# Attention hi/lo operand staging: two-part DRAM layout for Q and K rows, rearranged strip loads, a longer score lead, and different filler matmuls in the last turn

A Trainium2 kernel in raw Bass, reviewed for correctness before it was run.

## The reference

~~~python
import numpy as np
import jax
import jax.numpy as jnp
def _softmax(x, axis=-1):
    return jax.nn.softmax(x, axis=axis)
def _gelu(x):
    return jax.nn.gelu(x, approximate=True)
def _silu(x):
    return jax.nn.silu(x)
def _sigmoid(x):
    return jax.nn.sigmoid(x)
def _layernorm(x, axis=-1, eps=1e-05):
    m = jnp.mean(x, axis=axis, keepdims=True)
    v = jnp.var(x, axis=axis, keepdims=True)
    return (x - m) / jnp.sqrt(v + eps)
def _scatter_add(tgt, idx, src, axis=0):
    return tgt.at[idx].add(src)
def _segment_sum(src, seg, n):
    return jax.ops.segment_sum(src, seg, n)
kernel_name = 'mk_prb_d1_jaxref_r8_ab6775'
def setup_inputs(seed: int=0):
    np.random.seed(seed)
    _w = jnp.asarray
    def _L0_attn_setup():
        import jax, jax.numpy as jnp
        import numpy as np
        NUM_HEADS = 16
        PAD_ID = 0.0
        key = jax.random.key(seed)
        ks = jax.random.split(key, 9)
        B, T, C = (2, 256, 128)
        x = jax.random.normal(ks[0], (B, T, C), dtype=jnp.float32)
        lim = (6.0 / (C + C)) ** 0.5
        def w(k):
            return jax.random.uniform(k, (C, C), dtype=jnp.float32, minval=-lim, maxval=lim)
        def b(k):
            return jax.random.uniform(k, (C,), dtype=jnp.float32)
        return {'x': x, 'wq_w': w(ks[1]), 'wq_b': b(ks[2]), 'wk_w': w(ks[3]), 'wk_b': b(ks[4]), 'wv_w': w(ks[5]), 'wv_b': b(ks[6]), 'wo_w': w(ks[7]), 'wo_b': b(ks[8])}
    _L0_attn_in = _L0_attn_setup()
    def _L0_ffn_setup():
        import jax, jax.numpy as jnp
        import numpy as np
        N_EXP = 8
        TOP_K = 2
        CAPACITY_FACTOR = 1.25
        key = jax.random.key(seed)
        ks = jax.random.split(key, 5)
        B, T, D = (4, 128, 128)
        H = 4 * D
        E = N_EXP
        x = jax.random.normal(ks[0], (B, T, D), jnp.float32)
        gate_w = jax.random.normal(ks[1], (D, E), jnp.float32) * 0.02
        c_fc = jax.random.normal(ks[2], (E, D, H), jnp.float32) * 0.02
        fc_bias = jnp.zeros((E, 1, H), jnp.float32)
        c_proj = jax.random.normal(ks[3], (E, H, D), jnp.float32) * 0.02
        proj_bias = jnp.zeros((E, 1, D), jnp.float32)
        return dict(x=x, gate_w=gate_w, c_fc=c_fc, fc_bias=fc_bias, c_proj=c_proj, proj_bias=proj_bias)
    _L0_ffn_in = _L0_ffn_setup()
    _d = {'L0_attn_x': _L0_attn_in['x'], 'L0_attn_wq_w': _L0_attn_in['wq_w'], 'L0_attn_wq_b': _L0_attn_in['wq_b'], 'L0_attn_wk_w': _L0_attn_in['wk_w'], 'L0_attn_wk_b': _L0_attn_in['wk_b'], 'L0_attn_wv_w': _L0_attn_in['wv_w'], 'L0_attn_wv_b': _L0_attn_in['wv_b'], 'L0_attn_wo_w': _L0_attn_in['wo_w'], 'L0_attn_wo_b': _L0_attn_in['wo_b'], 'L0_ffn_gate_w': _L0_ffn_in['gate_w'], 'L0_ffn_c_fc': _L0_ffn_in['c_fc'], 'L0_ffn_fc_bias': _L0_ffn_in['fc_bias'], 'L0_ffn_c_proj': _L0_ffn_in['c_proj'], 'L0_ffn_proj_bias': _L0_ffn_in['proj_bias']}
    _x0 = _d['L0_attn_x']
    _d['L0_attn_x'] = jax.random.normal(jax.random.fold_in(jax.random.key(seed), 1), (8, 512, 128), dtype=_x0.dtype)
    del _x0
    return _d
def reference(L0_attn_x, L0_attn_wq_w, L0_attn_wq_b, L0_attn_wk_w, L0_attn_wk_b, L0_attn_wv_w, L0_attn_wv_b, L0_attn_wo_w, L0_attn_wo_b, L0_ffn_gate_w, L0_ffn_c_fc, L0_ffn_fc_bias, L0_ffn_c_proj, L0_ffn_proj_bias):
    def _L0_attn_ref(x, wq_w, wq_b, wk_w, wk_b, wv_w, wv_b, wo_w, wo_b):
        import jax, jax.numpy as jnp
        import numpy as np
        NUM_HEADS = 16
        PAD_ID = 0.0
        B, T, C = x.shape
        H = NUM_HEADS
        Dh = C // H
        scale = Dh ** (-0.5)
        q = (x @ wq_w.T + wq_b).reshape(B, T, H, Dh)
        k = (x @ wk_w.T + wk_b).reshape(B, T, H, Dh)
        v = (x @ wv_w.T + wv_b).reshape(B, T, H, Dh)
        scores = jnp.einsum('bthd,bshd->bhts', q, k) * scale
        key_mask = (x[:, :, 0] != PAD_ID)[:, None, None, :]
        scores = jnp.where(key_mask, scores, -jnp.inf)
        attn = jax.nn.softmax(scores, axis=-1)
        out = jnp.einsum('bhts,bshd->bthd', attn, v).reshape(B, T, C)
        return out @ wo_w.T + wo_b
    def _L0_ffn_ref(x, gate_w, c_fc, fc_bias, c_proj, proj_bias):
        import jax, jax.numpy as jnp
        import numpy as np
        N_EXP = 8
        TOP_K = 2
        CAPACITY_FACTOR = 1.25
        B, T, D = x.shape
        n = B * T
        E, k = (N_EXP, TOP_K)
        cap = int(CAPACITY_FACTOR * n * k / E)
        xt = x.reshape(n, D)
        logits = xt @ gate_w
        top_logits, top_idx = jax.lax.top_k(logits, k)
        masked = jnp.full_like(logits, -jnp.inf)
        masked = masked.at[jnp.arange(n)[:, None], top_idx].set(top_logits)
        router_probs = jax.nn.softmax(masked, axis=-1)
        exp_mask = jax.nn.one_hot(top_idx, E, dtype=jnp.int32)
        exp_mask = jnp.transpose(exp_mask, (1, 0, 2))
        exp_rank = jnp.cumsum(exp_mask.reshape(k * n, E), axis=0) - 1
        exp_rank = exp_rank.reshape(k, n, E)
        exp_mask = exp_mask * (exp_rank < cap).astype(jnp.int32)
        used_capacity = jnp.sum(exp_mask, axis=(0, 1))
        exp_rank = jnp.sum(exp_mask * exp_rank, axis=-1)
        exp_weights = exp_mask.astype(x.dtype) * router_probs[None]
        rank_oh = jax.nn.one_hot(exp_rank, cap, dtype=x.dtype)
        cb_weight = jnp.einsum('kne,knc->nec', exp_weights, rank_oh)
        sec_mask = (cb_weight != 0).astype(x.dtype)
        exp_batches = jnp.einsum('nec,nd->ecd', sec_mask, xt)
        h = jnp.einsum('ecd,edh->ech', exp_batches, c_fc) + fc_bias
        h = jax.nn.gelu(h, approximate=False)
        exp_out = jnp.einsum('ech,ehd->ecd', h, c_proj) + proj_bias
        out = jnp.einsum('nec,ecd->nd', cb_weight, exp_out)
        return out.reshape(B, T, D)
    x = L0_attn_x
    xn = _layernorm(x, axis=-1)
    x = x + _L0_attn_ref(xn, L0_attn_wq_w, L0_attn_wq_b, L0_attn_wk_w, L0_attn_wk_b, L0_attn_wv_w, L0_attn_wv_b, L0_attn_wo_w, L0_attn_wo_b) + _L0_ffn_ref(xn, L0_ffn_gate_w, L0_ffn_c_fc, L0_ffn_fc_bias, L0_ffn_c_proj, L0_ffn_proj_bias)
    return x
_drawn_inputs = setup_inputs
def setup_inputs(seed=0):
    import zlib
    import numpy as np
    out = dict(_drawn_inputs(seed))
    spreads = {'L0_ffn_fc_bias': (0.0, 0.625), 'L0_ffn_proj_bias': (0.0, 0.1)}
    factors = {'L0_attn_wk_b': 8.0}
    for name, (base, spread) in spreads.items():
        noise = np.random.default_rng([zlib.crc32(name.encode()), seed]).standard_normal(out[name].shape)
        drawn = base * np.exp(spread * noise) if base else spread * noise
        out[name] = jnp.asarray(drawn.astype(out[name].dtype))
    for name, factor in factors.items():
        out[name] = (out[name] * factor).astype(out[name].dtype)
    return out
~~~

## The kernel before

This version passed the check below.

Parts that the change does not touch are left out, as marked.

~~~python
from contextlib import ExitStack
import concourse.bass as bass
from concourse import mybir
from concourse.alu_op_type import AluOpType as ALU
F32 = mybir.dt.float32
F32R = mybir.dt.float32r
I32 = mybir.dt.int32
ACT = mybir.ActivationFunctionType
AX = mybir.AxisListType
P = 128
B, T, C = 8, 512, 128
H, DH = 16, 8
E, TOPK = 8, 2
HID = 4 * C
N = B * T
CAP = int(1.25 * N * TOPK / E)
SLOTS = E * CAP
NT = N // P
TT = T // P
HC = HID // P
ST = CAP // P
SCALE = float(DH) ** -0.5
EPS = 1e-5
MASKED = -float(2 ** 100)
UH = 8
UNITS = H // UH
GROUPS = 2 * TT
GB = UNITS * GROUPS
LEAD = 7
HALVES = 2 * UNITS
QUAD = 4
STRIP = P // QUAD
ROW_MASK = 3 * DH
ROW_MAX = ROW_MASK + 1
NR_MAX, NR_EXP = ROW_MASK + 1, ROW_MASK + 3
HI, LO = (1, 0), (0, 1)
BIGSLOT = 4.0 * SLOTS
CH = [(0, 512), (512, 512), (1024, 256)]
NCH = len(CH)
KN = TOPK * NT
EXPERTS_AFTER = 3
COMBINED_BY_POOL = 4
N_CONST, N_LATER = 8, 3
WR_DMAS, LOAD_DMAS, MAX_DMAS = 4, 8, 4
ZERO_DMAS = 10
D_FIRST = (LEAD + 4) * 2
D_TURN = GB * 2 + 3
D_EXPERTS_FROM = D_FIRST + EXPERTS_AFTER * D_TURN + D_TURN
GROUPS_BEFORE = (EXPERTS_AFTER + 1) * GB + 4
COMBINED_AT = {GROUPS_BEFORE + 13 + 7 * b: b for b in range(COMBINED_BY_POOL, B - 1)}
class Count:
    def __init__(self, since=0):
        self.count, self.since = 0, since
    def step(self, k=1):
        self.count += k
        self.since += k
    def value(self, k=0):
        return self.count + k
def x_filled(b, g):
    n = b * GB + g
    experts_before = E * HC * NCH if n >= GROUPS_BEFORE else 0
    attn_turned = (n - 2) // GB if n >= 2 else 0
    return 1 + 4 * (n + 1) + (n + 3) // 4 + attn_turned + experts_before
def maxima_taken(m):
    return x_filled(0, 4 * (m - 1)) + 1 if m else 1
BETWEEN = [("rows", 0), ("rows", 1), ("results", 0), ("rows", 2), ("results", 1), ("results", 2)]
D_EXPERT = len(BETWEEN)
def rows_item(e, c):
    return D_EXPERTS_FROM + (NCH + (e - 1) * D_EXPERT + BETWEEN.index(("rows", c)) if e else c)
def results_end(e):
    return D_EXPERTS_FROM + NCH + (e + 1) * D_EXPERT - (NCH if e == E - 1 else 0)
def build(nc, x, wq, wk, wv, gate, wo, bq, bk, bv, bo, c_fc, fcb, c_proj, pjb, ident_d, prefix_d, keys_d, tail_d, out):
    with ExitStack() as ctx:
        def sb(name, shape, dt=F32):
            return ctx.enter_context(nc.sbuf_tensor(name, shape, dt))
        def ps(name, shape=(P, 512)):
            return ctx.enter_context(nc.psum_tensor(name, list(shape), F32))
        def sem(name):
            return ctx.enter_context(nc.semaphore(name))
        q_rows = nc.dram_tensor("q_rows", [B, H, ROW_MASK, T], F32, kind="Internal").ap()
        k_rows = nc.dram_tensor("k_rows", [B, H, ROW_MAX, T], F32, kind="Internal").ap()
        slot_x = nc.dram_tensor("slot_x", [SLOTS, C], F32, kind="Internal").ap()
        slot_y = nc.dram_tensor("slot_y", [SLOTS, C], F32, kind="Internal").ap()
        ident = sb("ident", [P, P])
        prefix = sb("prefix", [P, P])
        prefix_r = sb("prefix_r", [P, P], F32R)
        ones_r = sb("ones_r", [P, P], F32R)
        ones = sb("ones", [P, P])
        keys = sb("keys", [P, 2 * E])
        wq_s, wk_s, wo_s = sb("wq_s", [C, C]), sb("wk_s", [C, C]), sb("wo_s", [C, C])
        wvg_s = sb("wvg_s", [C, C + E])
        bq_s, bk_s = sb("bq_s", [C, 1]), sb("bk_s", [C, 1])
        bv_s, bo_s = sb("bv_s", [P, C]), sb("bo_s", [P, C])
        acc = sb("acc", [P, NT, C])
        xn_all = sb("xn_all", [P, NT, C])
        v_all = sb("v_all", [P, NT, C])
        K = [sb(f"K{u}", [P, 2, T], F32R) for u in range(UNITS)]
        Q = [sb(f"Q{u}", [P, 2, T], F32R) for u in range(UNITS)]
        probs = sb("probs", [P, 8, T])
# ... lines 100 to 116 left out
        hid_f = hid[:, :, :].rearrange("p a b -> p (a b)")
        parts = {(w, q): hid_f[:, (2 * w + q) * 2 * T:(2 * w + q + 1) * 2 * T].rearrange("p (s t) -> p s t", s=2)
                 for w in range(2) for q in range(2)}
        xT = [ye[:, TT * q:TT * (q + 1), :].rearrange("p n c -> p (n c)") for q in range(2)]
# ... lines 121 to 128 left out
        rstd = [sb(f"rstd{q}", [P, TT]) for q in range(2)]
        mrow = [sb(f"mrow{q}", [1, T], F32R) for q in range(2)]
        logit = sb("logit", [P, NT, E])
        top = sb("top", [P, TOPK, NT])
# ... lines 133 to 202 left out
        def rows(t, b, k=0, n=TT):
            return t[:, bass.ds(b * TT + k, n), :]
        def wait(eng, s, value):
            if value > 0:
# ... lines 207 to 218 left out
        def _(sp):
            def load_x(b):
                sp.dma_start(rows(acc, b), rows(x_v, b)).then_inc(s_xin[b], 16)
            load_x(0)
            sp.dma_start(ident[:], ident_d).then_inc(s_ident, 16)
            load_x(1)
            for t, src in ((wq_s, wq), (bq_s, bq), (wk_s, wk), (bk_s, bk)):
                sp.dma_start(t[:], src).then_inc(s_const, 16)
            sp.dma_start(wvg_s[:, 0:C], wv).then_inc(s_const, 16)
            sp.dma_start(wvg_s[:, C:C + E], gate).then_inc(s_const, 16)
            sp.dma_start(bv_s[:], bv.to_broadcast([P, C])).then_inc(s_const, 16)
            sp.dma_start(bo_s[:], bo.to_broadcast([P, C])).then_inc(s_const, 16)
            for b in range(2, B):
                load_x(b)
            for t, src in ((prefix, prefix_d), (keys, keys_d), (wo_s, wo)):
                sp.dma_start(t[:], src).then_inc(s_later, 16)
            def write_stacks(b, q):
                sp.wait_ge(s_lo, b * 2 + 2)
                for w, stack in ((0, q_rows), (1, k_rows)):
                    three = stack[b, :, 0:ROW_MASK, :].rearrange("h (c r) t -> h c (r t)", r=3)
                    sp.dma_start(three[:, :, 0:2 * T], parts[w, q].rearrange("p s t -> p (s t)")).then_inc(s_wr[b], 16)
                    sp.dma_start(three[:, :, 2 * T:3 * T], parts[w, q][:, HI[w], :]).then_inc(s_wr[b], 16)
            def load_quad(b, u, q):
                h0 = u * UH + QUAD * q
                if u == 0 and q == 0:
                    sp.wait_ge(s_wr[b], WR_DMAS * 16)
                    sp.wait_ge(s_wm[b % 2], b // 2 * 16 + 16)
                for h in range(QUAD):
                    for tile, stack, n in ((Q[u], q_rows, ROW_MASK), (K[u], k_rows, ROW_MAX)):
                        sp.dma_start(tile[STRIP * h:STRIP * h + n, q, :].bitcast(F32), stack[b, h0 + h]
                                     ).then_inc(s_load[u][q], 16)
            def max_rows(u, q, m):
                sp.wait_ge(s_xd, maxima_taken(m))
                for h in range(QUAD):
                    at = STRIP * h + ROW_MAX
                    sp.dma_start(Q[u][at:at + 2, q, :].bitcast(F32), nmT[q][2 * h:2 * h + 2, :].bitcast(F32)
                                 ).then_inc(s_nq[q], 16)
            for b in range(3):
                write_stacks(b, b % 2)
            sp.wait_ge(s_ones, 2 * UNITS)
            load_quad(0, 0, 0)
            for b in range(3, 6):
                write_stacks(b, b % 2)
            load_quad(0, 0, 1)
            for b in range(6, B):
                write_stacks(b, b % 2)
                load_quad(0, 1, b % 2)
            for q in range(2):
                max_rows(0, q, q)
            def load_rows(e):
                sp.dma_start(xe[:], slot_x_v[e]).then_inc(s_xe, 16)
            def load_expert(e):
# ... lines 271 to 273 left out
                sp.dma_start(fcb_s[q][:], fcb[e]).then_inc(s_w[q], 16)
                sp.dma_start(pjb_s[q][:], pjb[e].to_broadcast([P, C])).then_inc(s_w[q], 16)
            def experts():
                for q in range(2):
# ... lines 278 to 326 left out
                put_out(b)
            sp.wait_ge(s_out, B * 16)
        @block.gpsimd
        def _(pool):
            for tile in (*Q, *K):
                nc.gpsimd.memset(tile[:].bitcast(F32), 1.0).then_inc(s_ones, 1)
            pool.wait_ge(s_const, N_CONST * 16)
            pool.wait_ge(s_later, N_LATER * 16)
            nc.gpsimd.memset(ones_r[:].bitcast(F32), 1.0)
            nc.gpsimd.tensor_copy(prefix_r[:], prefix[:]).then_inc(s_prefix, 1)
            def front(b, q):
                pool.wait_ge(s_xn, b + 1)
                pool.wait_ge(s_xT, b + 1)
                wait(pool, s_wm[q], b // 2 * 16)
                if b > 0:
                    add_bv(b - 1)
                nc.gpsimd.tensor_scalar(mrow[q][:], xT[q][0:1, :], 0.0, MASKED, ALU.is_equal, ALU.mult).then_inc(s_mask, 1)
                pool.wait_ge(s_mask, b + 1)
                pool.dma_start(k_rows[bass.ds(b, 1), :, ROW_MASK, :], mrow[q][:, None, :].bitcast(F32).to_broadcast([1, H, T])
                               ).then_inc(s_wm[q], 16)
            def add_bv(b):
                pool.wait_ge(s_ve, b * 2 + 2)
                nc.gpsimd.tensor_tensor(rows(v_all, b), rows(v_all, b), bv_s[:, None, :].to_broadcast([P, TT, C]), ALU.add)
            each_batch(front)
            add_bv(B - 1)
            for n in range(2):
                nc.gpsimd.memset(v_aug[n][:], 0.0).then_inc(s_fill, 1)
                pool.wait_ge(s_fill, 1 + 3 * n)
                for q in range(2):
                    va = v_aug[n][:].rearrange("p j (u r) c -> p (j u) r c", u=UNITS)
                    nc.gpsimd.memset(va[:, :, 4 * q:4 * q + 4, 16 + q], 1.0).then_inc(s_fill, 1)
            steps = [0]
            def link(ins):
                ins.then_inc(s_slots, 1)
                steps[0] += 1
                pool.wait_ge(s_slots, steps[0])
            pool.wait_ge(s_ranks, 1)
            pool.wait_ge(s_scan, 1)
            flat = [t.rearrange("p n e -> p (n e)") for t in (scan[:], total[:], rank[:], hot[:].bitcast(F32))]
            link(nc.gpsimd.tensor_tensor(flat[0], flat[0], flat[1], ALU.subtract))
            link(nc.gpsimd.tensor_tensor(flat[2], flat[0], flat[2], ALU.add))
            nc.gpsimd.tensor_tensor(scan[:], hot[:].bitcast(F32), keys[:, None, E:2 * E].to_broadcast([P, KN, E]), ALU.mult)
            link(nc.gpsimd.tensor_tensor(flat[2], flat[2], flat[3], ALU.mult))
            for half in (4, 2, 1):
                nc.gpsimd.tensor_tensor(rank[:, :, 0:half], rank[:, :, 0:half], rank[:, :, half:2 * half], ALU.add)
                link(nc.gpsimd.tensor_tensor(scan[:, :, 0:half], scan[:, :, 0:half], scan[:, :, half:2 * half], ALU.add))
            r_at, r_base = rank[:, :, 0], scan[:, :, 0]
            link(nc.gpsimd.tensor_scalar(keep[:], r_at, float(CAP), None, ALU.is_lt))
            link(nc.gpsimd.tensor_tensor(slot_f[:], r_at, keep[:], ALU.mult))
            link(nc.gpsimd.tensor_tensor(slot_f[:], slot_f[:], r_base, ALU.add))
            nc.gpsimd.tensor_copy(get_i[:], slot_f[:])
            link(nc.gpsimd.tensor_scalar(put_f[:], keep[:], -BIGSLOT, BIGSLOT, ALU.mult, ALU.add))
            link(nc.gpsimd.tensor_tensor(put_f[:], put_f[:], slot_f[:], ALU.add))
            pool.wait_ge(s_prob, 1)
            nc.gpsimd.tensor_tensor(wgt[:], prob[:], keep[:], ALU.mult)
            link(nc.gpsimd.tensor_copy(put_i[:], put_f[:]))
            for b in range(B):
                pool.wait_ge(s_wr[b], WR_DMAS * 16)
            per = SLOTS * C // P // ZERO_DMAS
            nc.gpsimd.memset(hid_f[:, 0:per], 0.0).then_inc(s_fill, 1)
            pool.wait_ge(s_fill, 7)
            for h in range(ZERO_DMAS):
                pool.dma_start(slot_x.rearrange("(p h r) c -> h p (r c)", p=P, h=ZERO_DMAS)[h], hid_f[:, 0:per]
                               ).then_inc(s_zero[h % 2], 16)
                wait(pool, s_zero[1 - h % 2], (h + 1) // 2 * 16)
            pool.wait_ge(s_xn, B)
            pool.wait_ge(s_zero[(ZERO_DMAS - 1) % 2], ZERO_DMAS // 2 * 16)
            for k in range(TOPK):
                for n in range(NT):
                    col = k * NT + n
                    wait(pool, s_put[col % 2], col // 2 * 16)
                    pool.indirect_dma_start(slot_x, bass.IndirectOffsetOnAxis(ap=put_i[:, col:col + 1], axis=0),
                                            xn_all[:, n, :], None, bounds_check=SLOTS - 1, oob_is_err=False
                                            ).then_inc(s_put[col % 2], 16)
                    if col < 2 * B and col % 2 == 1:
                        b = col // 2
                        nc.gpsimd.tensor_tensor(rows(acc, b), rows(acc, b), bo_s[:, None, :].to_broadcast([P, TT, C]),
                                                ALU.add).then_inc(s_bo, 1)
            for e in range(E):
                q = e % 2
                pool.wait_ge(s_w[q], e // 2 * 64 + 64)
                wide = "p (h c) -> p h c"
                nc.gpsimd.tensor_tensor(wfc_parts[q][0][:].rearrange(wide, c=P), wfc[q][:].rearrange(wide, c=P),
                                        ones[:, None, :].to_broadcast([P, HC, P]), ALU.mult).then_inc(s_split, 1)
                pool.wait_ge(s_split, e * 2 + 1)
                nc.gpsimd.tensor_tensor(wfc_parts[q][1][:], wfc[q][:], wfc_parts[q][0][:].bitcast(F32), ALU.subtract
                                        ).then_inc(s_split, 1)
            def combine(b):
                for q in range(2):
                    pool.wait_ge(s_get[b][q], TOPK * TT // 2 * 16)
                got = xn_all[:, b * TOPK * TT:(b + 1) * TOPK * TT, :].rearrange("p (k n) c -> p k n c", k=TOPK)
                weights = wgt[:].rearrange("p (k n) -> p k n", k=TOPK)[:, :, b * TT:(b + 1) * TT]
                for k in range(TOPK):
                    last = nc.gpsimd.tensor_tensor(got[:, k], got[:, k],
                                                   weights[:, k, :, None].to_broadcast([P, TT, C]), ALU.mult)
                link(last)
                link(nc.gpsimd.tensor_tensor(rows(acc, b), rows(acc, b), got[:, 0], ALU.add))
                nc.gpsimd.tensor_tensor(rows(acc, b), rows(acc, b), got[:, 1], ALU.add).then_inc(s_comb_p, 1)
            pool.wait_ge(s_slot, E * 16 + 16)
            for b in range(B):
                for k in range(TOPK):
                    for n in range(TT):
                        col = k * NT + b * TT + n
                        if k * TT + n >= 2:
                            pool.wait_ge(s_get[b][n % 2], (k * TT + n) // 2 * 16)
                        elif b > 0:
                            pool.wait_ge(s_get[b - 1][n % 2], TOPK * TT // 2 * 16)
                        pool.indirect_dma_start(gathered(b, k * TT + n), None, slot_y,
                                                bass.IndirectOffsetOnAxis(ap=get_i[:, col:col + 1], axis=0),
                                                bounds_check=SLOTS - 1, oob_is_err=False).then_inc(s_get[b][n % 2], 16)
                        if 0 < b <= COMBINED_BY_POOL and (k, n) == (0, 2):
                            combine(b - 1)
        @block.scalar
        def _(act):
            def high(b, q):
                if b > 1:
                    act.wait_ge(s_wr[b - 2], WR_DMAS * 16)
                for w, bias in ((0, bq_s), (1, bk_s)):
                    act.wait_ge(s_qk, b * 2 + w + 1)
                    nc.scalar.activation(parts[w, q][:, HI[w], :].bitcast(F32R), bQK[w][:], ACT.Identity, bias=bias[:]
                                         ).then_inc(s_hi, 1)
            def values(b):
                for h in range(2):
                    act.wait_ge(s_vg, b * 2 + h + 1)
                    pv = bD[h][:, 0, 0:2 * (C + E)].rearrange("p (n c) -> p n c", n=2)
                    nc.scalar.copy(rows(v_all, b, 2 * h, 2), pv[:, :, 0:C])
                    nc.scalar.copy(rows(logit, b, 2 * h, 2), pv[:, :, C:C + E]).then_inc(s_ve, 1)
            def front(b, q):
                act.wait_ge(s_var, b + 1)
                if b == 0:
                    act.wait_ge(s_eps, 1)
                nc.scalar.activation(std[q][:], mv[q][:, :, 1], ACT.Sqrt, bias=eps[:]).then_inc(s_std, 1)
                if b > 0:
                    high(b - 1, 1 - q)
                    values(b - 1)
                act.wait_ge(s_tp, b + 1)
                wait(act, s_vg, (b - 1) * 2)
                wait(act, s_mask, b - 1)
# ... lines 465 to 480 left out
            def maxima(m, q):
                wait(act, s_nq[q], m // 2 * (MAX_DMAS * 16))
                taken(nc.scalar.copy(nmT[q][:], next_x()[0:8, :]))
            def group(b, g, last=False, first=False):
# ... lines 485 to 513 left out
            def experts():
                for e in range(E):
# ... lines 516 to 520 left out
                    for hc in range(HC):
                        for c, (c0, w) in enumerate(CH):
                            taken(nc.scalar.activation(hid[:, hc, c0:c0 + w], next_x()[:, 0:w], ACT.Gelu,
                                                       bias=fcb_s[q][:, hc:hc + 1]))
            fill_v(0)
            maxima(0, 0)
            for g in range(4):
                group(0, g, first=True)
            def turn(b, with_experts, last):
                for g in range(4, GB):
# ... lines 531 to 539 left out
            each_turn(turn)
        @block.vector
        def _(dve):
            chain = [0]
# ... lines 544 to 547 left out
            F = 2
            def moments(b, q):
                dve.wait_ge(s_xin[b], 16)
                for k in range(TT):
                    last = nc.vector.bn_stats(stats[q][:, k, :], rows(acc, b, k, 1).rearrange("p n c -> p (n c)"))
                last.then_inc(s_chain, 1)
                dve.wait_ge(s_chain, b * F + 1 if b == 0 else b * F)
                for k in range(TT):
                    last = nc.vector.bn_aggr(mv[q][:, k, :], stats[q][:, k, :])
                last.then_inc(s_var, 1)
            def norm(b, q):
                dve.wait_ge(s_std, b + 1)
                nc.vector.reciprocal(rstd[q][:], std[q][:]).then_inc(s_chain, 1)
                dve.wait_ge(s_chain, (b + 1) * F if b == B - 1 else (b + 1) * F + 1)
                for k in range(TT):
                    last = nc.vector.tensor_scalar(rows(xn_all, b, k, 1).rearrange("p n c -> p (n c)"),
                                                   rows(acc, b, k, 1).rearrange("p n c -> p (n c)"),
                                                   mv[q][:, k, 0:1], rstd[q][:, k:k + 1], ALU.subtract, ALU.mult)
                last.then_inc(s_xn, 1)
            def late(b, q):
                for w, bias in ((0, bq_s), (1, bk_s)):
                    dve.wait_ge(s_hi, b * 2 + w + 1)
                    nc.vector.scalar_tensor_tensor(out=parts[w, q][:, LO[w], :].bitcast(F32R), in0=bQK[w][:], scalar=bias[:],
                                                   in1=parts[w, q][:, HI[w], :], op0=ALU.add, op1=ALU.subtract).then_inc(s_lo, 1)
            def front(b, q):
                if b < B - 1:
                    moments(b + 1, 1 - q)
                norm(b, q)
                if b > 0:
                    late(b - 1, 1 - q)
            nc.vector.memset(eps[:], EPS).then_inc(s_eps, 1)
            nc.vector.memset(ones[:], 1.0).then_inc(s_slot, 16)
            moments(0, 0)
            each_batch(front)
            late(B - 1, 1)
            chain[0] = B * F
            dve.wait_ge(s_later, N_LATER * 16)
            lg = logit[:]
            hot_k = hot[:].rearrange("p (k n) e -> p k n e", k=TOPK)
            wide = [P, NT, E]
            dve.wait_ge(s_ve, 2 * B)
            for k in range(TOPK):
                link(nc.vector.tensor_reduce(top[:, k, :], lg, AX.X, ALU.max))
                link(nc.vector.tensor_tensor(r_eq[:], lg, top[:, k, :, None].to_broadcast(wide), ALU.is_equal))
                link(nc.vector.tensor_tensor(r_key[:], r_eq[:], keys[:, None, 0:E].to_broadcast(wide), ALU.mult))
                link(nc.vector.tensor_reduce(kmax[:], r_key[:], AX.X, ALU.max))
                ins = nc.vector.tensor_tensor(hot_k[:, k], r_key[:], kmax[:, :, None].to_broadcast(wide), ALU.is_equal)
                if k == TOPK - 1:
                    ins.then_inc(s_hot, 1)
                else:
                    link(ins)
                    link(nc.vector.scalar_tensor_tensor(out=lg, in0=hot_k[:, k].bitcast(F32), scalar=MASKED, in1=lg, op0=ALU.mult,
                                                        op1=ALU.add))
            nc.vector.tensor_tensor(gap[:], top[:, 1, :], top[:, 0, :], ALU.subtract).then_inc(s_gap, 1)
            d = Count()
            own = Count()
# ... lines 604 to 612 left out
            def scores_max(s):
                q, k = (s // TT) % 2, s % TT
                for pair in range(2):
                    take()
                    nc.vector.tensor_reduce(nmax[q][:, k, 2 * pair:2 * pair + 2], bank()[:], AX.X, ALU.max, negate=True
                                            ).then_inc(s_dd, 1)
                    d.step()
                if k == TT - 1:
                    dve.wait_ge(s_dd, d.value())
                    chained(nc.vector.tensor_copy(nmhl[q][:, :, :, 0], nmax[q][:]))
                    nc.vector.tensor_tensor(nmhl[q][:, :, :, 1], nmax[q][:], nmhl[q][:, :, :, 0].bitcast(F32), ALU.subtract
                                            ).then_inc(s_nm, 1)
            def normalise(u):
# ... lines 626 to 641 left out
            def experts():
                def rows_in(e, c):
                    c0, w = CH[c]
                    dve.wait_ge(s_xhi, e * NCH + c + 1)
                    nc.vector.tensor_tensor(xeT[1][:, c0:c0 + w], bank()[:, 0, 0:w], xeT[0][:, c0:c0 + w].bitcast(F32),
                                        ALU.subtract).then_inc(s_dd, 1)
                    d.step()
                def results(e, c):
# ... lines 650 to 654 left out
                    nc.vector.tensor_tensor(ye[:, k0:k0 + nk, :], bank()[:, 0, 0:w].rearrange("p (k c) -> p k c", c=C),
                                            pjb_s[e % 2][:, None, :].to_broadcast([P, nk, C]), ALU.add).then_inc(s_dd, 1)
                    d.step()
                for c in range(NCH):
# ... lines 659 to 694 left out
            chained(nc.vector.reciprocal(prob[:, 0:NT], kmax[:]))
            nc.vector.tensor_tensor(prob[:, NT:KN], prob[:, 0:NT], gap[:], ALU.mult).then_inc(s_prob, 1)
            dve.wait_ge(s_ranks, 1)
            for e in range(E):
# ... lines 699 to 717 left out
            each_turn(turn)
        @block.tensor
        def _(pe):
            def products(b, q):
                pe.wait_ge(s_xT, b + 1)
                pe.wait_ge(s_const, N_CONST * 16)
                for w, weights in ((0, wq_s), (1, wk_s)):
                    wait(pe, s_lo, b * 2 - 1 + w)
                    nc.tensor.matmul(bQK[w][:], weights[:], xT[q], start=True, stop=True).then_inc(s_qk, 1)
                for h in range(2):
                    wait(pe, s_ve, b * 2 - 1 + h)
                    for n in range(2):
                        k = 2 * h + n
                        last = nc.tensor.matmul(bD[h][:, 0, n * (C + E):(n + 1) * (C + E)], xT[q][:, k * P:(k + 1) * P], wvg_s[:],
                                                start=True, stop=True)
                    last.then_inc(s_vg, 1)
            def front(b, q):
# ... lines 735 to 738 left out
                for k in range(TT):
                    last = nc.tensor.transpose(bX[q][:, k * P:(k + 1) * P], rows(xn_all, b, k, 1).rearrange("p n c -> p (n c)"),
                                               ident[:])
                last.then_inc(s_tp, 1)
# ... lines 743 to 745 left out
            d = Count()
            hot_f = hot[:].rearrange("p n e -> p (n e)")
            def free():
                wait(pe, s_dd, d.value(-1))
                return bD[d.value() % 2]
            def done(ins):
                ins.then_inc(s_d, 1)
                d.step()
            def strip(tile, q, h, rows_used, cols=slice(0, T)):
                return tile[STRIP * h:STRIP * h + rows_used, q, cols]
            x = Count()
            def next_x():
                wait(pe, s_xd, x.value(-2))
                return bX[x.value() % 3]
            def filled(ins):
                ins.then_inc(s_x, 1)
                x.step()
            def scores_for_max(b, u, s, pair):
                q, k = s // TT, s % TT
                if k == 0 and pair == 0:
                    pe.wait_ge(s_load[u][q], b * (LOAD_DMAS * 16) + LOAD_DMAS * 16)
                to = free()
                for n in range(2):
                    h = 2 * pair + n
                    rows_used = slice(STRIP * h, STRIP * h + NR_MAX)
                    last = nc.tensor.matmul(to[:, n, :], Q[u][rows_used, q, k * P:(k + 1) * P], K[u][rows_used, q, :],
                                            start=True, stop=True)
                done(last)
            def maxima(m, q):
                pe.wait_ge(s_nm, m + 1)
                to = next_x()
                for k in range(TT):
                    last = nc.tensor.transpose(to[0:8, k * P:(k + 1) * P],
                                               nmhl[q][:, k, :, :].rearrange("p h s -> p (h s)").bitcast(F32), ident[:])
                filled(last)
            def scores(b, g, h):
                u, q, j = g // GROUPS, (g % GROUPS) // 4, g % 4
                if j == 0 and h == 0:
                    pe.wait_ge(s_nq[q], (b * UNITS + u) * (MAX_DMAS * 16) + MAX_DMAS * 16)
                rows_used = slice(STRIP * h, STRIP * h + NR_EXP)
                filled(nc.tensor.matmul(next_x()[:], K[u][rows_used, q, j * P:(j + 1) * P], Q[u][rows_used, q, :],
                                        start=True, stop=True))
                if h == QUAD - 1:
                    exp_done[b * GB + g] = x.value()
            exp_done = {}
            def with_v(b, g):
                u, q, j = g // GROUPS, (g % GROUPS) // 4, g % 4
# ... lines 793 to 797 left out
                for h in range(QUAD):
                    last = nc.tensor.matmul(bPV[32 * h:32 * h + 32, :], v_aug[b % 2][:, j, u * UH + QUAD * q + h, :],
                                            probs[:, (g % 2) * 4 + h, :], start=(g % GROUPS == 0),
                                            stop=(g % GROUPS == GROUPS - 1))
                last.then_inc(s_pv, 1)
            def turned(src, to, n=TT):
                for k in range(n):
                    last = nc.tensor.transpose(to[:, k * P:(k + 1) * P], src(k), ident[:])
                return last
            def output_sums(b, u):
                pe.wait_ge(s_pvo, b * UNITS + u + 1)
                done(turned(lambda k: pv_s[:, k * P:(k + 1) * P], free()[:, 0, :]))
            def project(x_since):
                pe.wait_ge(s_xd, x.value(-x_since))
                to = free()
                for k in range(TT):
                    last = nc.tensor.matmul(to[:, 0, k * P:(k + 1) * P], attnT[:, k * P:(k + 1) * P], wo_s[:], start=True,
                                            stop=True)
                done(last)
            def attn_turned(since=2):
                pe.wait_ge(s_dd, d.value(-since))
                filled(turned(lambda k: attn[:, k, :], next_x()))
            def group(b, g, last=False, first=False):
                def ahead(pair):
                    head = g + LEAD
                    if head < GB:
                        scores_for_max(b, head // UH, head % UH, pair)
                    elif not last:
                        scores_for_max(b + 1, 0, head - GB, pair)
                    else:
                        nc.tensor.matmul(free()[:, 1, :], ones_r[:], hot_f, start=True, stop=True)
                if g % 4 == 1 and not (last and g // 4 == 3):
                    maxima(b * HALVES + g // 4 + 1, (g // 4 + 1) % 2)
                scores(b, g, 0)
                ahead(0)
                scores(b, g, 1)
                ahead(1)
                scores(b, g, 2)
                if g > 0:
                    with_v(b, g - 1)
                elif not first:
                    with_v(b - 1, GB - 1)
                if g == 1 and not first:
                    output_sums(b - 1, 1)
                if g == 2 and not first:
                    attn_turned()
                if g == 3 and not first:
                    project(4)
                if g == GROUPS + 1:
                    output_sums(b, 0)
                scores(b, g, 3)
            def experts():
                def rows_in(e, c):
                    pe.wait_ge(s_xe, e * 16 + 16)
                    c0, w = CH[c]
                    done(turned(lambda k: xe[:, c0 // P + k, :], free()[:, 0, :], w // P))
                    return d.value()
                def up(e, chunks):
                    q = e % 2
                    pe.wait_ge(s_split, e * 2 + 2)
                    for hc in range(HC):
                        for c, (c0, w) in enumerate(CH):
                            if hc == 0:
                                pe.wait_ge(s_xhi, e * NCH + c + 1)
                            hi, lo = (t[:, hc * P:(hc + 1) * P] for t in wfc_parts[q])
                            to = next_x()[:, 0:w]
                            nc.tensor.matmul(to, lo, xeT[0][:, c0:c0 + w], start=True, stop=False)
                            nc.tensor.matmul(to, hi, xeT[0][:, c0:c0 + w], start=False, stop=False)
                            if hc == 0:
                                pe.wait_ge(s_dd, chunks[c])
                            filled(nc.tensor.matmul(to, hi, xeT[1][:, c0:c0 + w], start=False, stop=True))
                            gelu_done[c] = x.value()
                gelu_done = [0] * NCH
                def down(e, c):
                    c0, w = CH[c]
                    pe.wait_ge(s_xd, gelu_done[c])
                    to = free()
                    for k in range(w // P):
                        for hc in range(HC):
                            last = nc.tensor.matmul(to[:, 0, k * P:(k + 1) * P], hid[:, hc, c0 + k * P:c0 + (k + 1) * P],
                                                    wpj[e % 2][:, hc, :], start=(hc == 0), stop=(hc == HC - 1))
                    done(last)
# ... lines 880 to 892 left out
            for pair in range(2):
                scores_for_max(0, 0, 0, pair)
            pe.wait_ge(s_lo, 2 * B)
            for _ in range(6):
                nc.tensor.matmul(bPV[:], ident[:], rows(xn_all, B - 1).rearrange("p n c -> p (n c)"), start=True, stop=True)
# ... lines 898 to 900 left out
            nc.tensor.matmul(bX[1][:], prefix_r[:], hot_f, start=True, stop=True)
            nc.tensor.matmul(bPV[:], ones_r[:], hot_f, start=True, stop=True).then_inc(s_rank, 1)
            def keep_clock(n):
                for _ in range(n):
# ... lines 905 to 931 left out
def kernel(L0_attn_x, L0_attn_wq_w, L0_attn_wq_b, L0_attn_wk_w, L0_attn_wk_b, L0_attn_wv_w, L0_attn_wv_b, L0_attn_wo_w,
# ... lines 933 to 943 left out
    ins = {
# ... lines 945 to 954 left out
        "keys": np.tile(keys, (P, 1)),
# ... lines 956 to 959 left out
    for name, a in ins.items():
        a = np.ascontiguousarray(a)
        arrays[f"in_{name}"] = a
        args.append(nc.dram_tensor(f"in_{name}", a.shape, mybir.dt.from_np(a.dtype), kind="ExternalInput").ap())
    out = nc.dram_tensor("out_0", [N, C], F32, kind="ExternalOutput").ap()
# ... lines 965 to 968 left out
~~~

## The change

The Q and K stacks in DRAM now hold each channel's low and high part once, instead of three rows per channel, so each batch writes its stacks with two DMAs instead of four. The loads build the three product terms: Q gets high, high, low and K gets low, high, high plus the mask row, through a broadcast source and a permuted source. The row-maximum products run eight groups ahead instead of seven. The filler matmuls of the last turn take the shape of ordinary score products, which keeps the tensor engine busy in the same way.

~~~diff
--- before.py
+++ after.py
@@ -25,24 +25,24 @@
 UH = 8
 UNITS = H // UH
 GROUPS = 2 * TT
 GB = UNITS * GROUPS
-LEAD = 7
+LEAD = 8
 HALVES = 2 * UNITS
 QUAD = 4
 STRIP = P // QUAD
 ROW_MASK = 3 * DH
 ROW_MAX = ROW_MASK + 1
 NR_MAX, NR_EXP = ROW_MASK + 1, ROW_MASK + 3
-HI, LO = (1, 0), (0, 1)
+HI, LO = 1, 0
 BIGSLOT = 4.0 * SLOTS
 CH = [(0, 512), (512, 512), (1024, 256)]
 NCH = len(CH)
 KN = TOPK * NT
 EXPERTS_AFTER = 3
 COMBINED_BY_POOL = 4
 N_CONST, N_LATER = 8, 3
-WR_DMAS, LOAD_DMAS, MAX_DMAS = 4, 8, 4
+WR_DMAS, LOAD_DMAS, MAX_DMAS = 2, 16, 4
 ZERO_DMAS = 10
 D_FIRST = (LEAD + 4) * 2
 D_TURN = GB * 2 + 3
 D_EXPERTS_FROM = D_FIRST + EXPERTS_AFTER * D_TURN + D_TURN
@@ -76,10 +76,10 @@
         def ps(name, shape=(P, 512)):
             return ctx.enter_context(nc.psum_tensor(name, list(shape), F32))
         def sem(name):
             return ctx.enter_context(nc.semaphore(name))
-        q_rows = nc.dram_tensor("q_rows", [B, H, ROW_MASK, T], F32, kind="Internal").ap()
-        k_rows = nc.dram_tensor("k_rows", [B, H, ROW_MAX, T], F32, kind="Internal").ap()
+        q_rows = nc.dram_tensor("q_rows", [B, H, DH, 2, T], F32, kind="Internal").ap()
+        k_rows = nc.dram_tensor("k_rows", [B, H, DH + 1, 2, T], F32, kind="Internal").ap()
         slot_x = nc.dram_tensor("slot_x", [SLOTS, C], F32, kind="Internal").ap()
         slot_y = nc.dram_tensor("slot_y", [SLOTS, C], F32, kind="Internal").ap()
         ident = sb("ident", [P, P])
         prefix = sb("prefix", [P, P])
@@ -234,20 +234,23 @@
                 sp.dma_start(t[:], src).then_inc(s_later, 16)
             def write_stacks(b, q):
                 sp.wait_ge(s_lo, b * 2 + 2)
                 for w, stack in ((0, q_rows), (1, k_rows)):
-                    three = stack[b, :, 0:ROW_MASK, :].rearrange("h (c r) t -> h c (r t)", r=3)
-                    sp.dma_start(three[:, :, 0:2 * T], parts[w, q].rearrange("p s t -> p (s t)")).then_inc(s_wr[b], 16)
-                    sp.dma_start(three[:, :, 2 * T:3 * T], parts[w, q][:, HI[w], :]).then_inc(s_wr[b], 16)
+                    sp.dma_start(stack[b, :, 0:DH].rearrange("h c s t -> h c (s t)"), parts[w, q].rearrange("p s t -> p (s t)")
+                                 ).then_inc(s_wr[b], 16)
             def load_quad(b, u, q):
                 h0 = u * UH + QUAD * q
                 if u == 0 and q == 0:
                     sp.wait_ge(s_wr[b], WR_DMAS * 16)
                     sp.wait_ge(s_wm[b % 2], b // 2 * 16 + 16)
                 for h in range(QUAD):
-                    for tile, stack, n in ((Q[u], q_rows, ROW_MASK), (K[u], k_rows, ROW_MAX)):
-                        sp.dma_start(tile[STRIP * h:STRIP * h + n, q, :].bitcast(F32), stack[b, h0 + h]
-                                     ).then_inc(s_load[u][q], 16)
+                    at = STRIP * h
+                    for start, stop, tile, src in (
+                            (0, 2 * DH, Q[u], q_rows[b, h0 + h, :, HI, :][None, :, :].to_broadcast([2, DH, T])),
+                            (2 * DH, ROW_MASK, Q[u], q_rows[b, h0 + h, :, LO, :]),
+                            (0, 2 * DH, K[u], k_rows[b, h0 + h, 0:DH].rearrange("c s t -> s c t")),
+                            (2 * DH, ROW_MAX, K[u], k_rows[b, h0 + h, :, HI, :])):
+                        sp.dma_start(tile[at + start:at + stop, q, :].bitcast(F32), src).then_inc(s_load[u][q], 16)
             def max_rows(u, q, m):
                 sp.wait_ge(s_xd, maxima_taken(m))
                 for h in range(QUAD):
                     at = STRIP * h + ROW_MAX
@@ -341,9 +344,9 @@
                 if b > 0:
                     add_bv(b - 1)
                 nc.gpsimd.tensor_scalar(mrow[q][:], xT[q][0:1, :], 0.0, MASKED, ALU.is_equal, ALU.mult).then_inc(s_mask, 1)
                 pool.wait_ge(s_mask, b + 1)
-                pool.dma_start(k_rows[bass.ds(b, 1), :, ROW_MASK, :], mrow[q][:, None, :].bitcast(F32).to_broadcast([1, H, T])
+                pool.dma_start(k_rows[bass.ds(b, 1), :, DH, HI, :], mrow[q][:, None, :].bitcast(F32).to_broadcast([1, H, T])
                                ).then_inc(s_wm[q], 16)
             def add_bv(b):
                 pool.wait_ge(s_ve, b * 2 + 2)
                 nc.gpsimd.tensor_tensor(rows(v_all, b), rows(v_all, b), bv_s[:, None, :].to_broadcast([P, TT, C]), ALU.add)
@@ -442,9 +445,9 @@
                 if b > 1:
                     act.wait_ge(s_wr[b - 2], WR_DMAS * 16)
                 for w, bias in ((0, bq_s), (1, bk_s)):
                     act.wait_ge(s_qk, b * 2 + w + 1)
-                    nc.scalar.activation(parts[w, q][:, HI[w], :].bitcast(F32R), bQK[w][:], ACT.Identity, bias=bias[:]
+                    nc.scalar.activation(parts[w, q][:, HI, :].bitcast(F32R), bQK[w][:], ACT.Identity, bias=bias[:]
                                          ).then_inc(s_hi, 1)
             def values(b):
                 for h in range(2):
                     act.wait_ge(s_vg, b * 2 + h + 1)
@@ -566,10 +569,10 @@
                 last.then_inc(s_xn, 1)
             def late(b, q):
                 for w, bias in ((0, bq_s), (1, bk_s)):
                     dve.wait_ge(s_hi, b * 2 + w + 1)
-                    nc.vector.scalar_tensor_tensor(out=parts[w, q][:, LO[w], :].bitcast(F32R), in0=bQK[w][:], scalar=bias[:],
-                                                   in1=parts[w, q][:, HI[w], :], op0=ALU.add, op1=ALU.subtract).then_inc(s_lo, 1)
+                    nc.vector.scalar_tensor_tensor(out=parts[w, q][:, LO, :].bitcast(F32R), in0=bQK[w][:], scalar=bias[:],
+                                                   in1=parts[w, q][:, HI, :], op0=ALU.add, op1=ALU.subtract).then_inc(s_lo, 1)
             def front(b, q):
                 if b < B - 1:
                     moments(b + 1, 1 - q)
                 norm(b, q)
@@ -770,8 +773,13 @@
                     rows_used = slice(STRIP * h, STRIP * h + NR_MAX)
                     last = nc.tensor.matmul(to[:, n, :], Q[u][rows_used, q, k * P:(k + 1) * P], K[u][rows_used, q, :],
                                             start=True, stop=True)
                 done(last)
+            def unused_products():
+                to = free()
+                for n in range(2):
+                    at = STRIP * n
+                    nc.tensor.matmul(to[:, n, :], Q[1][at:at + NR_MAX, 1, 0:P], K[1][at:at + NR_MAX, 1, :], start=True, stop=True)
             def maxima(m, q):
                 pe.wait_ge(s_nm, m + 1)
                 to = next_x()
                 for k in range(TT):
@@ -824,9 +832,9 @@
                         scores_for_max(b, head // UH, head % UH, pair)
                     elif not last:
                         scores_for_max(b + 1, 0, head - GB, pair)
                     else:
-                        nc.tensor.matmul(free()[:, 1, :], ones_r[:], hot_f, start=True, stop=True)
+                        unused_products()
                 if g % 4 == 1 and not (last and g // 4 == 3):
                     maxima(b * HALVES + g // 4 + 1, (g // 4 + 1) % 2)
                 scores(b, g, 0)
                 ahead(0)
~~~

## The check

The check is the build for the chip, then a run in the instruction-level simulator with its race detector on. The run must end, and the outputs must be finite and agree with the reference within bounds. The ways it can end:

A. it passes
B. a data race: two accesses to the same memory (SBUF, PSUM or DRAM) that nothing orders, a PSUM bank conflict among them
C. a semaphore race: a wait that different increments can meet, or an increment or clear that is not ordered with a wait and can change what the wait sees
D. deadlock or hang: instructions wait on each other for ever, whether the build finds the cycle, the simulator stops, or the run times out
E. NaN or inf turns up in an output or on the way
F. wrong values: finite, but they differ from the reference by more than the check allows
G. a read of memory that was never written or still holds another tile's data, or an access out of bounds
H. the build refuses the kernel: no space, an operand or instruction that the hardware rules do not allow, or a check of the builder such as low-precision accumulation
I. the chip stops the program with an error

## The review, before the run

**Operand layout.** `HI, LO = 1, 0` now holds for both Q and K.
- Q strip rows 0–7 and 8–15 are the high part, from the `[2, DH, T]` broadcast. Rows 16–23 are the low part.
- K rows 0–7 are low and 8–15 high (`"c s t -> s c t"`). Rows 16–24 are nine rows of `k_rows[b, h0 + h, :, HI, :]`.
- The products are hi·lo, hi·hi and lo·hi, the same three terms as before.
- Row 24 is Q's memset 1.0 times the mask, which the pool queue writes at `k_rows[..., DH, HI, :]`.
- K rows 25–26 keep their ones, and `max_rows` still fills Q rows 25–26.

**Unwritten DRAM.** `k_rows[:, :, DH, LO, :]` is never written. The permuted load stops at `0:DH` and the nine-row load takes only `HI`, so nothing reads it.

**DMA shapes.** Source `[2, 8, 512]` goes to destination `[16, 512]`. Element counts and 2 KiB runs agree, and the SBUF side steps partitions in dim 0 only. The old write already paired `[16, 8, 1024]` with `[128, 1024]`, with K's rows not mergeable, so unequal shapes are accepted. The zero step is on the source, which the Trainium skill ("DMA: Bandwidth & Descriptors") allows.

**Semaphores.**
- `s_wr[b]` gets two DMAs, 32. `load_quad`, ACT's `high` and the pool all wait `WR_DMAS * 16` = 32.
- `s_load[u][q]` gets 4 heads × 4 DMAs × 16 = 256 per batch. PE waits `b * 256 + 256`, up to 2048, so no partial set can meet the wait.
- The four DMAs of a strip write disjoint partitions, 0–15 and 16–23 or 16–24.

**`parts` reuse.** ACT writes HI after `s_wr[b - 2]`. DVE writes LO after `s_hi`. SP reads after `s_lo`. The chain is unchanged.

**LEAD = 8, maxima.** `maxima(m)` at group G = 4m−3 needs step 4m+3 = G+6. PE has issued up to G+7 by then, where it used to be exactly G+6, so there is more slack. `nmhl[q]` is rewritten after step 4m+11, issued at group 4m+3. PE runs in order, so the transpose at group 4m−3 is already finished.

**LEAD = 8, loads.** Step 0 of batch b+1 now runs at group 8 of b. Its slot is free after group 3. The other quads are needed at groups 12, 16 and 20 and are free after 7, 11 and 15. The maxima that SP must also wait for come at groups 5, 9, 13 and 17. Loading before or after the matching `max_rows` therefore leaves no cycle. At startup all four quads are issued before any `max_rows`.

**Item counts.** `D_FIRST = (LEAD + 4) * 2` becomes 24, and `D_EXPERTS_FROM` follows. `attn_turned` with `since=2` runs in group 2, whose head is 10, so it still has two items after the output sums.

**`unused_products`.** In the last turn it runs for g = 8..15 and writes both halves of `free()` without `done`.
- `free()` waits `s_dd >= d-1`, so the reader of item d−2 has left that pair of banks. The next real item uses the same pair, in PE order.
- Strips 0 and 1 go to different banks, as in `scores_for_max`. Before `output_sums` writes the same bank, the full-height `with_v` matmuls and full-height transposes share row groups with strip 0, so row tiles do not overlap there.
- Its operands were loaded and waited for at group 4 (step 12).
- `max_rows(1, 1, 31)` may land during these reads. In strips 0 and 1 it writes partitions 25–26 and 57–58, while the matmuls read 0–24 and 32–56. The bytes are disjoint, provided the detector resolves partitions.

**Numerics.** The same three partial products are summed in a different row order, with the same max subtraction.

**Least trust.** The startup and turn loops of PE, DVE and SP are not all visible. They must take the lead from `LEAD` rather than a literal 7, and SP must not place a later `max_rows` in front of a load that is now needed one group earlier. The constants at the top derive from `LEAD`, and so does the visible `ahead`, which speaks for a parametric schedule.

Chances: A 0.82, B 0.05, C 0.01, D 0.05, E 0.01, F 0.02, G 0.01, H 0.03, I 0.00.

Forecast: A

## The result

The version passed the check.

## An earlier try

An earlier version of this change failed with a data race:

~~~text
PsumBankConflict: PSUM bank conflict (core 0): PE WRITE(bD1) and the earlier PE WRITE(bD1) both use PSUM bank 5, partitions 0-31, and nothing orders them: the earlier instruction is PE instruction #2527 and engine PE is only synchronized with PE instructions through #2520. PSUM collision: two Tensor Engine matmuls from different row tiles (stationary operands at SBUF partitions 0 and 64, tiling mode 32x128) write the same PSUM bank quadrant (partitions 0-127 and 0-127) without ordering. The PE array runs different row tiles of one tiling mode concurrently; on trn2 this is NRT error 1004 (PSUM_COLLISION) at 4 or more fp32 columns per matmul and silently wrong sums at 1-2 columns. Order the two with a semaphore wait, or put them on different banks. (neuron-cc's scheduler fences such pairs, in a pass concourse does not run; Tile serializes the accesses to each PSUM bank.)
Prior Instruction I-8318 :  PE Matmult wait:S[s_dd]>=324 out=[dt.float32@bD1_set:[[1024, 128], [1, 512]]] in=[dt.float32r@K1_set+512:[[1024, 25], [1, 512]], dt.float32r@Q1_set+512:[[1024, 25], [1, 128]]] start_tensor_calc=True stop_tensor_calc=True tile_size=(32, 128) tile_position=(0, 0) 
[cut]
~~~

From that version to this one:

~~~diff
--- before.py
+++ after.py
@@ -768,22 +768,22 @@
                 if k == 0 and pair == 0:
                     pe.wait_ge(s_load[u][q], b * (LOAD_DMAS * 16) + LOAD_DMAS * 16)
                 to = free()
                 for n in range(2):
                     h = 2 * pair + n
                     rows_used = slice(STRIP * h, STRIP * h + NR_MAX)
                     last = nc.tensor.matmul(to[:, n, :], Q[u][rows_used, q, k * P:(k + 1) * P], K[u][rows_used, q, :],
                                             start=True, stop=True)
                 done(last)
-            def unused_products(pair):
+            def unused_products():
                 to = free()
                 for n in range(2):
-                    at = STRIP * (2 * pair + n)
+                    at = STRIP * n
                     nc.tensor.matmul(to[:, n, :], Q[1][at:at + NR_MAX, 1, 0:P], K[1][at:at + NR_MAX, 1, :], start=True, stop=True)
             def maxima(m, q):
                 pe.wait_ge(s_nm, m + 1)
                 to = next_x()
                 for k in range(TT):
                     last = nc.tensor.transpose(to[0:8, k * P:(k + 1) * P],
                                                nmhl[q][:, k, :, :].rearrange("p h s -> p (h s)").bitcast(F32), ident[:])
                 filled(last)
             def scores(b, g, h):
@@ -827,19 +827,19 @@
                 filled(turned(lambda k: attn[:, k, :], next_x()))
             def group(b, g, last=False, first=False):
                 def ahead(pair):
                     head = g + LEAD
                     if head < GB:
                         scores_for_max(b, head // UH, head % UH, pair)
                     elif not last:
                         scores_for_max(b + 1, 0, head - GB, pair)
                     else:
-                        unused_products(pair)
+                        unused_products()
                 if g % 4 == 1 and not (last and g // 4 == 3):
                     maxima(b * HALVES + g // 4 + 1, (g // 4 + 1) % 2)
                 scores(b, g, 0)
                 ahead(0)
                 scores(b, g, 1)
                 ahead(1)
                 scores(b, g, 2)
                 if g > 0:
                     with_v(b, g - 1)
~~~

## Which parts matter

Each of these was run through the same check:

- the change without its part at lines 247 to 345 (from `for tile, stack, n in ((Q[u], q_rows, ROW_MASK), (K[u], k_rows, ROW_MA`) of the kernel before: was refused by the build ("AssertionError: in_.size() = 8192, out.size() = 12288 in_.shape = (8, 2, 512), out.shape = (24, 512) /   line 969, in kernel: build(nc, *args, out) /   line 218, in build: @block.sync")
- the change without its part at lines 774 to 828 (from `def maxima(m, q):`) of the kernel before: passed the check

## Why

**The filler matmuls.** This is the riskiest place, and the earlier try decides it. `unused_products` calls `free()` but never `done`, so `d` does not move. `ahead(0)` and `ahead(1)` of one group therefore get the same pair of banks and the same wait.

The earlier try used `at = STRIP * (2 * pair + n)`. With n = 0, one call reads its stationary operand at partition 0 and the next at partition 64. Both write half 0 of the same bD.

The tool named exactly this: "two Tensor Engine matmuls from different row tiles (stationary operands at SBUF partitions 0 and 64, tiling mode 32x128)". The prior instruction's `S[s_dd]>=324` fits `free()`. There `d.value(-1)` = 324 gives d = 325, an odd value, hence `bD1`.

The wait does not help. It asks for DVE's reads of earlier items, which says nothing about the filler just issued. The kernel now has `at = STRIP * n`: half 0 always gets strip 0 and half 1 always strip 1, so repeated calls stay in one row tile per bank. That edit is the only difference between the failing version and this one.

**Why `scores_for_max` may use strips 2 and 3.** It ends with `done(last)`, so pair 1 takes the other bD. Before a bD is used again, `wait(pe, s_dd, d.value(-1))` requires DVE to have read the item that last filled it. At group 8 the filler lands on the bD that held strips 0 and 1. After `output_sums` at group 9 (`GROUPS + 1`) it lands on the one that held strips 2 and 3. That item was read before the wait was met.

**The old filler.** The version without the filler part also passed. It kept LEAD = 8 and the `ones_r[:]` matmul, whose stationary operand covers all 128 partitions. The new filler is therefore not needed for right values, and LEAD = 8 holds without it.

**The longer lead.** `maxima(m)` runs at group 4m−3 and needs step 4m+3. With LEAD = 7 the last step issued was exactly 4m+3; now it is 4m+4. `nmhl[q]` is rewritten after step 4m+11, issued at group 4m+3, which is later on PE than the transpose that reads it.

**The operand rows.** Q strips hold high, high, low and K strips hold low, high, high, so each channel gives hi·lo, hi·hi and lo·hi, as before. The mask sits at `k_rows[..., DH, HI, :]` and is loaded as the ninth row of `(2 * DH, ROW_MAX, K[u], k_rows[b, h0 + h, :, HI, :])`. Nothing writes `k_rows[:, :, DH, LO, :]`, and the permuted load stops at `0:DH`. Taking `LO` for the nine rows would read unwritten DRAM (not run).

The run without the load part was refused: `in_.size() = 8192, out.size() = 12288`. The old loader cannot fill 24 rows from the two-part layout. It shows that element counts are checked; it does not show that a wrong order of equal size would be caught at build.

**The counts.** Two writes give 32, as `WR_DMAS * 16` asks. Four heads with four loads give 256, as `LOAD_DMAS * 16` asks. Leaving `WR_DMAS` at 4 would wait for 64 that never come. Leaving `LOAD_DMAS` at 8 would let PE start before all the rows have landed (both not run).

**Not settled.** No run isolates LEAD, the HI/LO order or the two counts. Nor does any run show how far the lead could grow, or whether the filler shape brings any speed.

## On a chip

The Trainium skill ("PSUM — Partial Sum Buffer") says different row tiles of one tiling mode that write one bank and quadrant at the same time raise error 1004, or give silently wrong sums at 1-2 columns; the simulator's detector flagged that rule in the earlier try, but no chip run is shown for the fixed filler. The skill's "DMA: Bandwidth & Descriptors" takes the engine count from the slowest dimension, so the Q load with a leading broadcast of 2 may use at most two DMA engines. That bears on speed rather than values, and no timing is shown.

## The review in hindsight

The forecast was right. The deciding step was the look at `unused_products`: it "writes both halves of `free()` without `done`", and "Strips 0 and 1 go to different banks, as in `scores_for_max`". Those two facts bear directly on the conflict that the earlier try hit.

One step is thinner than it looks. The comparison with `scores_for_max` covers the two matmuls of one call. It does not set the call from `ahead(0)` against the call from `ahead(1)`, which write the same two banks because `d` stays put. The earlier try failed exactly there. Writing down bank and strip for two calls in a row (0/0, 1/1, then 0/0, 1/1) closes the point from the code alone. Beyond one call, the review compared row tiles with the full-height `output_sums` and what precedes it.

The lead, load and semaphore arithmetic (one step of slack, 32 and 256) agrees with the code. The pass does not contradict it, though no run tests those numbers one by one. The lead was rightly named as the place that rested most on unquoted loops.

## What to carry to other kernels

When a filler or dummy matmul takes a buffer from a rotating helper without advancing its counter, list the bank and the stationary operand's start partition for consecutive calls. Two row tiles of one tiling mode on one bank quadrant need a semaphore wait or an explicit drain between them, and PE program order does not replace it. A filler that was safe with a full-height operand needs this check again when it becomes a quarter-height one. When a DRAM layout changes, the builder catches a mismatch in element count, so check by hand the row order and any rows that are never written.
